# A change to a kernel

A Trainium2 kernel in raw Bass. Each change is traced through the code before it is run; then its result is given, and at the end why.

## The inputs

From the reference program:

~~~python
kernel_name = 'mk_adaln_d1_jaxref_r2_60d3a0'
~~~

The reference program's inputs, by name, type and shape:

~~~text
L0_attn_hidden_states: float32 [1, 8192, 512]
L0_attn_Wq: float32 [512, 512]
L0_attn_bq: float32 [512]
L0_attn_Wk: float32 [512, 512]
L0_attn_bk: float32 [512]
L0_attn_Wv: float32 [512, 512]
L0_attn_bv: float32 [512]
L0_attn_Wo: float32 [512, 512]
L0_attn_bo: float32 [512]
L0_ffn_Wv: float32 [512, 512]
L0_ffn_bv: float32 [512]
L0_ffn_Wg: float32 [8, 512]
L0_ffn_bg: float32 [8]
L0_ffn_Wp: float32 [8, 8, 512]
L0_ffn_alpha: float32 []
L0_ffn_g_r: float32 [8]
L0_ffn_b_r: float32 [8]
L0_ffn_g_c: float32 [8]
L0_ffn_b_c: float32 [8]
L0_ffn_W1: float32 [8, 32, 512]
L0_ffn_b1: float32 [8, 32]
L0_ffn_W2: float32 [8, 512, 32]
L0_ffn_b2: float32 [8, 512]
L0_c: float32 [1, 512]
L0_wmod: float32 [512, 3072]
~~~

## The kernel

This version passes the check below. Parts that the changes do not touch are left out, as marked.

~~~python
from contextlib import ExitStack
import concourse.bass as bass
from concourse import mybir
ALU = mybir.AluOpType
ACT = mybir.ActivationFunctionType
AX = mybir.AxisListType
F32 = mybir.dt.float32
F32R = mybir.dt.float32r
P = 128
D = 512
KB = D // P
HEADS = 16
DH = D // HEADS
E = 8
# ... lines 15 to 18 left out
C = HID + PV + E
CG = C // DH + 1
EPS = 1e-5
SMALL_LOADS = 15
WARM_UP = 10
# ... lines 24 to 30 stand in the diff
        53: ["", "o1"], 54: ["", "o2"], 55: ["", "o3"]}
PREP_STEPS = 57
MOD2_LOADS = {-1: 0, 1: 1, 6: 2, 9: 3}
def f32(ap):
    return ap.bitcast(F32)
def wait_count(eng, sem, n):
    if not isinstance(n, int) or n > 0:
        eng.wait_ge(sem, n)
def sweep_tiles(step, first, last):
    for i in range(first, last + 1):
        step(i, i % 2)
# ... lines 42 to 46 left out
def live(t, tiles):
    return not isinstance(t, int) or 0 <= t < tiles
# ... lines 49 to 56 left out
def build(nc, x, Wq, bq, Wk, bk, Wv, bv, Wo, bo, fWv, fbv, Wg, bg, Wp, alpha, g_r, b_r, g_c, b_c,
          W1, b1, W2, b2, c, wmod, out):
    T = x.shape[1] // P
    assert T % 2 == 0 and T > PREP_STEPS
    J = T // 2
    xt = x.rearrange("a (t p) d -> (a t p) d", p=P)
    ot = out.rearrange("a (t p) d -> (a t p) d", p=P)
# ... lines 64 to 69 stand in the diff
    with ctx:
        def sb(name, shape, dt=F32, stack=ctx):
            return stack.enter_context(nc.sbuf_tensor(name, shape, dt))
        def sem(name):
            return ctx.enter_context(nc.semaphore(name))
        ps = ctx.enter_context(nc.psum_tensor("ps", [P, 8, D], F32))
        ident = sb("ident", [P, P])
        headmask = sb("headmask", [P, P])
        ones = sb("ones", [P, P])
        neg_half = sb("neg_half", [P, 8])
        half = sb("half", [P, 2 * E])
        raw_v = sb("raw_v", [P, KB, D])
        bo_ga = sb("bo_ga", [P, D])
# ... lines 83 to 92 stand in the diff
        woT = raw_v
        sb_col = sb("sb_col", [P, KB])
        cb1_col = sb("cb1_col", [P, KB])
        small = sb("small", [P, 2])
        qf = sb("qf", [P, 2, D])
        out_t = qf
        xin = sb("xin", [P, 2, D])
# ... lines 100 to 102 left out
        rstd = sb("rstd", [P, 2])
        xn = sb("xn", [P, 2, D])
# ... lines 105 to 111 stand in the diff
        bf_row = sb("bf_row", [P, C])
        c_hi = sb("c_hi", [P, KB, C], F32R)
# ... lines 114 to 119 left out
        xT_hi = sb("xT_hi", [P, 2, D], F32R)
        xT_lo = sb("xT_lo", [P, 2, D], F32R)
        early = ExitStack()
        wk_hi = sb("wk_hi", [P, KB, D], F32R, early)
        wk_lo = sb("wk_lo", [P, KB, D], F32R, early)
        wq_hi = sb("wq_hi", [P, KB, D], F32R, early)
        wq_lo = sb("wq_lo", [P, KB, D], F32R, early)
# ... lines 127 to 141 left out
        wtmp = sb("wtmp", [P, 2, D], F32, early)
        catT = sb("catT", [P, KB, CG * DH], F32, early)
        acc_c = sb("acc_c", [P, C], F32, early)
        bk_row = sb("bk_row", [P, D], F32, early)
        xq = sb("xq", [P, 2, D], F32, early)
        exp_k = sb("exp_k", [P, 2, D], F32, early)
        zk = sb("zk", [P, 2, D], F32, early)
        kf = zk
        bq_row = sb("bq_row", [P, D], F32, early)
        zq = qf
        exp_q = sb("exp_q", [P, 2, D], F32, early)
# ... lines 153 to 203 left out
        ws = sb("ws", [P, P], F32, late)
        mt = [x1[:, b * D:(b + 1) * D] for b in range(KB)]
        kvm = x1[:, 4 * D:5 * D].rearrange("p (b n) -> p b n", n=P)
        late.close()
        c_in = sem("c_in")
# ... lines 209 to 225 stand in the diff
        v_in = sem("v_in")
        o_in = sem("o_in")
# ... lines 228 to 235 left out
        dve_const = sem("dve_const")
        dve_step = sem("dve_step")
# ... lines 238 to 244 stand in the diff
        m_block = sem("m_block")
        kv_cleared = sem("kv_cleared")
# ... lines 247 to 251 left out
        prep_psum = sem("prep_psum")
        prep_hi = sem("prep_hi")
        prep_taken = sem("prep_taken")
        prep_tmp = sem("prep_tmp")
        weights_ready = sem("weights_ready")
        x_in = [sem("x_in0"), sem("x_in1")]
# ... lines 258 to 261 left out
        xn_done = sem("xn_done")
        xnh_done = sem("xnh_done")
        xnl_done = sem("xnl_done")
        xTb_done = sem("xTb_done")
        xTh_done = sem("xTh_done")
        xTl_done = sem("xTl_done")
        k_psum = sem("k_psum")
# ... lines 269 to 276 left out
        q_psum = sem("q_psum")
# ... lines 278 to 348 left out
        bank_xT = ps[:, 4, :]
        bank_k, bank_q = ps[:, 6, :], ps[:, 7, :]
        bank_qaT, bank_x2T = ps[:, 4, :], ps[:, 2, :]
        def bank_y(h):
            return ps[:, h, :]
# ... lines 354 to 356 left out
        two_aT = ps[:, 4:6, 0:2 * P]
        def by_pe(j):
            return j < FIRST_TURNED or j > LAST_TURNED
        def bank_o(h):
# ... lines 361 to 373 stand in the diff
        JOB = {j: n for n, j in enumerate([j for j in JOBS if j[0] != "o" and j[:2] != "w2"])}
        SUMMED = {j: n for n, j in enumerate([j for step_jobs in PREP.values() for j in step_jobs
                                              if j[:3] == "cat" or j[:2] == "fv" or j[:1] in ("u", "v")])}
        W_TURNS = {j: n for n, j in enumerate([j for step_jobs in PREP.values() for j in step_jobs
                                               if j[:3] == "cat" or j[:2] == "w2" or j[:1] in ("o", "v")])}
        TAKE = {j: n for n, j in enumerate([j for j in JOBS if j not in SUMMED])}
        def bank(j):
            return ps[:, BANK[j], :]
        def bank_free(eng, j):
            before = [k for k in JOBS[:JOBS.index(j)] if BANK[k] == BANK[j]]
            if before and before[-1] in TAKE:
                eng.wait_ge(prep_taken, TAKE[before[-1]] + 1)
            elif before:
                eng.wait_ge(acc_step, SUMMED[before[-1]] + 1)
        HI_JOBS = (["k0", "k1", "k2", "k3", "q0", "q1", "q2", "q3"]
                   + [j for j in JOBS if j[:2] in ("fv", "w2") or j[0] == "u"] + ["g0", "g1", "g2", "g3"])
# ... lines 390 to 399 stand in the diff
            return slice(DH * i, DH * (i + 1))
        def slab(raw, b):
            return raw.rearrange("p (g j f) -> p g j f", j=KB, f=DH)[:, :, b, :]
        def groups(row):
            return row.rearrange("p (g t) -> p g t", t=DH)
        def quarters(row):
            return row.rearrange("p (j i d) -> p i j d", i=KB, j=KB)
        def natural(row):
            return row.rearrange("p (i j d) -> p i j d", i=KB, j=KB)
# ... lines 409 to 414 left out
        def _(sp):
            sp.dma_start(c_col[:, 0, :], c.rearrange("a (p b) -> p (a b)", p=P)).then_inc(c_in, 16)
            sp.dma_start(xin[:, 0, :], xt[rows(0), :]).then_inc(x_in[0], 16)
            wm = wmod.rearrange("(p b) (v n) -> p b v n", p=P, n=D)
            def quarter_load(raw, src, i, signal):
                sp.dma_start(raw[quarter(i), :].rearrange("p (g f) -> p g f", f=P),
# ... lines 421 to 437 stand in the diff
                if i == T - 2:
                    sp.wait_ge(xn_done, T)
                    bx_load(0)
                    sp.wait_ge(weights_ready, 1)
                    sp.wait_ge(q_out[0], 32)
# ... lines 443 to 448 stand in the diff
                        for q in range(KB):
                            sp.dma_start(col_in[DH * q:DH * q + 1, n, :],
                                         src.rearrange("(a n) -> a n", a=1)[:, q * P:(q + 1) * P]).then_inc(rows_in, 16)
                    for row, src in ((bo_ga, bo), (fbv_row, fbv)):
                        row_load(row[:], src, rows_in)
                if i in (4, 5, 7, 8):
                    n = (4, 5, 7, 8).index(i)
                    cols = slice(n * P, (n + 1) * P)
                    sp.dma_start(raw_cat[quarter(n), 0:E, :], W1[:, :, cols].rearrange("e i f -> i e f")).then_inc(cat_in, 16)
                    sp.dma_start(raw_cat[quarter(n), E:E + PV // DH, :],
                                 Wp[:, :, cols].rearrange("(g e) q f -> (e q) g f", g=PV // DH)).then_inc(cat_in, 16)
                    sp.dma_start(raw_cat[DH * n:DH * n + E, CG - 1, :], Wg[:, cols]).then_inc(cat_in, 16)
# ... lines 461 to 481 left out
            def q_store(i, s):
                sp.wait_ge(qf_done, i + 1)
                sp.dma_start(q_dram[rows(i), :], qf[:, s, :]).then_inc(q_out[s], 16)
            def pair_rows(j):
                return bass.ds(j * 2 * P, 2 * P)
            def bx_load(j):
                sp.dma_start(xin[:], xt[pair_rows(j), :].rearrange("(h p) d -> p h d", p=P)).then_inc(bx_in, 16)
            def q_load(j):
                wait_count(sp, q_back, 64 * j)
                for i in range(KB):
                    sp.dma_start(q_of(j)[DH * i:DH * (i + 1), :].rearrange("p (n f) -> p n f", f=P),
                                 q_dram[pair_rows(j), i * P:(i + 1) * P].rearrange("(n t) f -> t n f", t=DH)).then_inc(q_back, 16)
            def step(i, s):
                if live(i + 2, T) and not (isinstance(i, int) and i < 0):
# ... lines 496 to 503 stand in the diff
                    sp.wait_ge(xn_out[s], bounced(i + 2, s))
                    sp.wait_ge(xTb_done, i + 1)
                    for c4 in range(KB):
                        sp.dma_start(xq[DH * c4:DH * (c4 + 1), s, :].rearrange("p (g f) -> p g f", f=P),
# ... lines 508 to 514 stand in the diff
            sp.wait_ge(qz_done, 1)
            q_load(2)
# ... lines 517 to 559 left out
        def _(pool):
            steps = [0]
            def link(ins):
                steps[0] += 1
                ins.then_inc(pool_step, 1)
                pool.wait_ge(pool_step, steps[0])
# ... lines 566 to 668 left out
        def _(act):
# ... lines 670 to 674 left out
            def hi_tmp(j, dst):
                act.wait_ge(prep_tmp, TMP[j] + 1)
                nc.scalar.copy(dst, wtmp[:, TMP[j] % 2, :]).then_inc(prep_hi, 1)
            def prepare(i, n):
                for j in prep_job(i, n):
                    b = int(j[-1]) if j[-1].isdigit() else 0
                    if j in ("ga", "gb"):
                        act.wait_ge(prep_psum, JOB[j] + 1)
                        nc.scalar.copy(wtmp[:, 1, :], bank(j)).then_inc(prep_taken, 1)
                    elif j[:2] == "fv":
                        hi_tmp(j, v_hi[:, b, :])
                    elif j[:2] == "w2":
                        hi_tmp(j, w2_hi[:, b, :])
                    elif j[0] == "u":
                        hi_scaled(j, c_hi[:, b, :], cb1_col[:, b:b + 1])
# ... lines 690 to 697 stand in the diff
            def xn_high(i, s):
                act.wait_ge(xn_done, i + 1)
# ... lines 700 to 729 stand in the diff
                if live(i - 1, T) and i < T - 1:
                    q_exponential(i - 1, 1 - s)
# ... lines 732 to 734 left out
                if live(i, T):
                    act.wait_ge(zk_done, i + 1)
                    wait_count(act, kf_done, i - 1)
                    nc.scalar.activation(exp_k[:, s, :], zk[:, s, :], ACT.Relu, scale=-1.0).then_inc(rk_done, 1)
                    act.wait_ge(rk_done, i + 1)
                    nc.scalar.activation(exp_k[:, s, :], exp_k[:, s, :], ACT.Exp, scale=-1.0).then_inc(ek_done, 1)
                    act.wait_ge(kf_done, i + 1)
# ... lines 742 to 748 stand in the diff
            def x2T_high(j, h):
                t = 2 * j + h
                if j < FIRST_TURNED:
                    act.wait_ge(x2T_psum, t + 1)
                elif by_pe(j):
# ... lines 754 to 757 left out
                nc.scalar.copy(xT_hi[:, h, :], bank_x2T).then_inc(x2Th_done, 1)
# ... lines 759 to 783 left out
            def deviations(j, h):
# ... lines 785 to 787 left out
                nc.scalar.activation(neg_mean[:, h:h + 1], row_sum[:, h:h + 1], ACT.Copy,
                                     scale=-1.0 / D).then_inc(neg_mean_done, 1)
# ... lines 790 to 800 left out
            def normalised(j, h):
                act.wait_ge(shift_done, j + 1)
                dst, src = (xn[:, h, :], x1_of(j, h)) if by_pe(j) else (quarters(xn[:, h, :]), natural(x1_of(j, h)))
# ... lines 804 to 893 left out
        def _(dve):
            steps = [0]
            def link(ins):
                steps[0] += 1
                ins.then_inc(dve_step, 1)
                dve.wait_ge(dve_step, steps[0])
# ... lines 900 to 903 left out
            def statistics(i, s):
                dve.wait_ge(x_in[s], landed(i, s))
                nc.vector.bn_stats(stats[:, s, :], xin[:, s, :]).then_inc(stats_done, 1)
                dve.wait_ge(stats_done, i + 1)
            def mean_var(i, s):
                nc.vector.bn_aggr(mv[:, s, :], stats[:, s, :]).then_inc(mv_done, 1)
            def var_eps(i, s):
                dve.wait_ge(mv_done, i + 1)
                nc.vector.tensor_scalar(veps[:, s:s + 1], mv[:, s, 1:2], EPS, None, ALU.add).then_inc(veps_done, 1)
            def normed(i, s):
                dve.wait_ge(rstd_done, i + 1)
                if isinstance(i, int) and i <= 3:
                    wait_count(dve, xTb_done, i - 1)
                else:
                    dve.wait_ge(xn_out[s], bounced(i - 2, s))
                wait_count(dve, xnh_done, i - 1)
                wait_count(dve, xnl_done, i - 1)
                dst, src = (xn[:, s, :], xin[:, s, :]) if i < 2 else (quarters(xn[:, s, :]), natural(xin[:, s, :]))
                nc.vector.tensor_scalar(dst, src, mv[:, s, 0:1], rstd[:, s:s + 1],
                                        ALU.subtract, ALU.mult).then_inc(xn_done, 1)
# ... lines 924 to 938 left out
            nc.vector.tensor_tensor(c_col[:, 2, :], c_col[:, 0, :], c_col[:, 1, :], ALU.mult).then_inc(silu_done, 1)
            def full(j):
                dve.wait_ge(prep_psum, JOB[j] + 1)
            def taken_by(ins, j):
                ins.then_inc(prep_taken, 1)
                dve.wait_ge(prep_taken, TAKE[j] + 1)
            accs = [0]
            def accumulate(acc, src, col, first):
                if accs[0]:
                    dve.wait_ge(acc_step, accs[0])
                if first:
                    ins = nc.vector.tensor_scalar(acc, src, col, None, ALU.mult)
                else:
                    ins = nc.vector.scalar_tensor_tensor(out=acc, in0=src, scalar=col, in1=acc, op0=ALU.mult, op1=ALU.add)
# ... lines 953 to 997 stand in the diff
                dve.wait_ge(wmv_in[v], 16)
                if b == 0:
                    ins = nc.vector.tensor_scalar(mod2[:, v, :], wm_in[:, v % 2, b, :], c_col[:, 2, b:b + 1], None, ALU.mult)
                else:
                    dve.wait_ge(mod2_done, KB * v + b)
                    ins = nc.vector.scalar_tensor_tensor(out=mod2[:, v, :], in0=wm_in[:, v % 2, b, :],
                                                         scalar=c_col[:, 2, b:b + 1], in1=mod2[:, v, :],
                                                         op0=ALU.mult, op1=ALU.add)
                ins.then_inc(mod2_done, 1)
            def gate(j, v):
                dve.wait_ge(prep_taken, TAKE[j] + 1)
# ... lines 1009 to 1014 left out
            def scaled(i):
                for j in prep_job(i, 1):
                    if j in TMP:
# ... lines 1018 to 1020 left out
                        else:
                            bank_free(dve, j)
                            dve.wait_ge(w2_in, 16 * SMALL_LOADS)
                            nc.vector.transpose(bank(j).rearrange("p (t g) -> p g t", t=DH),
                                                groups(raw_w2[:, int(j[-1]), :])).then_inc(w_turned, 1)
                            dve.wait_ge(w_turned, W_TURNS[j] + 1)
                        nc.vector.scalar_tensor_tensor(out=wtmp[:, TMP[j] % 2, :], in0=bank(j), scalar=scalar, in1=gb,
                                                       op0=ALU.mult, op1=ALU.mult).then_inc(prep_tmp, 1)
            def tmp_low(j, lo, hi):
                dve.wait_ge(prep_tmp, TMP[j] + 1)
                dve.wait_ge(prep_hi, HI[j] + 1)
                return nc.vector.tensor_tensor(lo, wtmp[:, TMP[j] % 2, :], f32(hi), ALU.subtract)
            LOGITS = slice(HID + PV, C)
            def prepare(i, n):
                for j in prep_job(i, n):
# ... lines 1036 to 1041 stand in the diff
                        dve.wait_ge(w_turned, W_TURNS[j] + 1)
                        accumulate(acc_v[:], wvT[:, b, :], sa4_col[:, b:b + 1], b == 0)
                        continue
                    if j[:3] == "cat":
                        dve.wait_ge(cat_in, 16 * 3 * KB)
                        nc.vector.transpose(groups(catT[:, b, :]),
                                            raw_cat[:].rearrange("p g (j f) -> p g j f", f=DH)[:, :, b, :]).then_inc(w_turned, 1)
# ... lines 1049 to 1051 left out
                        nc.vector.tensor_scalar(catT[:, b, LOGITS], catT[:, b, LOGITS], small[:, 1:2], None,
                                                ALU.subtract).then_inc(cat_done, 1)
# ... lines 1054 to 1061 left out
                    if j[0] == "o":
                        bank_free(dve, j)
                        dve.wait_ge(o_in, 16 * KB)
                        nc.vector.transpose(groups(bank(j)), slab(raw_o[:], b)).then_inc(w_turned, 1)
                        dve.wait_ge(w_turned, W_TURNS[j] + 1)
                        taken_by(nc.vector.tensor_tensor(woT[:, b, :], bank(j), ga, ALU.mult), j)
                        continue
                    if j[:2] == "w2":
# ... lines 1070 to 1078 stand in the diff
                        taken_by(nc.vector.tensor_scalar(cb1_col[:], bank(j)[:, KB:2 * KB], 1.0, None, ALU.add), j)
                    elif j[:2] == "fv":
                        tmp_low(j, v_lo[:, b, :], v_hi[:, b, :])
                        accumulate(acc_fv[:], bank(j), sb_col[:, b:b + 1], b == 0)
                    elif j[0] == "u":
                        low(j, bank(j)[:, 0:C], cb1_col[:, b:b + 1], c_hi[:, b, :], c_lo[:, b, :])
                        accumulate(acc_c[:], bank(j)[:, 0:C], sb_col[:, b:b + 1], False)
                    elif j == "bc":
# ... lines 1087 to 1090 left out
                        link(nc.vector.tensor_scalar(bcat[:, LOGITS], bcat[:, LOGITS], small[:, 1:2], None, ALU.subtract))
                        taken_by(nc.vector.tensor_tensor(bf_row[:], bank(j)[:, 0:C], bcat[:], ALU.add), j)
                    elif j == "bfv":
                        taken_by(nc.vector.tensor_tensor(b2raw[:], bank(j), b2raw[:], ALU.add), j)
                        link(nc.vector.tensor_tensor(b2raw[:], b2raw[:], gb, ALU.mult))
                        for h in range(2):
                            hi, lo = slice(64 * h, 64 * h + 2 * E), slice(64 * h + 32, 64 * h + 32 + E)
# ... lines 1098 to 1111 stand in the diff
            def b2_and_value_bias():
                dve.wait_ge(w2_in, 16 * SMALL_LOADS)
                dve.wait_ge(mod2_done, 4 * KB)
                nc.vector.memset(f32(b2st[:]), 0.0)
                link(nc.vector.tensor_tensor(b2raw[:], b2raw[:], fbv_row[:], ALU.add))
            def router_constants():
# ... lines 1118 to 1123 left out
                nc.vector.tensor_copy(small[:, 0:1], bf_row[:, 0:1]).then_inc(weights_ready, 1)
            def q_biased(i, s):
                dve.wait_ge(q_psum, i + 1)
                wait_count(dve, q_out[s], landed(i, s) - 16)
                nc.vector.tensor_tensor(zq[:, s, :], bank_q, bq_row[:], ALU.add).then_inc(zq_done, 1)
            def q_feature(i, s):
                dve.wait_ge(eq_done, i + 1)
                nc.vector.scalar_tensor_tensor(out=qf[:, s, :], in0=zq[:, s, :], scalar=0.0,
                                               in1=exp_q[:, s, :], op0=ALU.max, op1=ALU.add).then_inc(qf_done, 1)
            def step(i, s):
# ... lines 1134 to 1140 stand in the diff
                    var_eps(i + 2, s)
                if live(i + 1, T) and i > 0:
# ... lines 1143 to 1147 left out
                if live(i, T):
                    dve.wait_ge(k_psum, i + 1)
                    wait_count(dve, kh_done, i - 1)
# ... lines 1151 to 1157 stand in the diff
                if ahead:
                    normed(i + 2, s)
                if live(i + 1, T) and not early_turn:
                    xT_low(i + 1, 1 - s)
                if live(i, T):
                    dve.wait_ge(ek_done, i + 1)
                    nc.vector.scalar_tensor_tensor(out=kf[:, s, :], in0=zk[:, s, :], scalar=0.0,
                                                   in1=exp_k[:, s, :], op0=ALU.max, op1=ALU.add).then_inc(kf_done, 1)
                    scaled(i)
                    dve.wait_ge(kf_done, i + 1)
                    dve.wait_ge(kh_done, i + 1)
# ... lines 1169 to 1176 stand in the diff
                    b2_and_value_bias()
                if isinstance(i, int) and i == PREP_STEPS - 1:
                    router_constants()
            sweep_tiles(step, 0, T - 1)
            g_rows, bias_row = rt[:, 1:3, :].rearrange("p k e -> p (k e)"), rt[:, 4, :]
            def over(ap, shape):
                return ap.unsqueeze(2).to_broadcast(shape)
            def denominators(j):
                dve.wait_ge(qks_done, j + 1)
                wait_count(dve, deneps_done, j)
                nc.vector.tensor_reduce(den[:].rearrange("p h n -> p (h n)"), qks[:].rearrange("p h (n d) -> p (h n) d", d=DH),
                                        AX.X, ALU.add).then_inc(den_done, 1)
# ... lines 1189 to 1452 left out
        def _(pe):
            pe.wait_ge(dve_const, 1)
            pe.wait_ge(pool_const, 1)
            def three(dst, parts, start, stop, low_ready=None, n_low=0, taken=None, between=None):
# ... lines 1457 to 1465 left out
                for n, (ah, al_, bh, bl) in enumerate(parts):
                    last = nc.tensor.matmul(dst, al_, bh, start=False, stop=stop and n == len(parts) - 1)
                return last
            def transposes(j, raw, fb):
                bank_free(pe, j)
                for n in range(KB):
                    last = nc.tensor.transpose(natural(bank(j))[:, :, n, :], raw[:, n, fb * P:(fb + 1) * P], ident[:])
# ... lines 1473 to 1480 left out
            def columns(j, col, parts):
                for b in range(KB):
                    for n, (part, pick) in enumerate(parts):
                        last = nc.tensor.matmul(bank(j)[:, col + b:col + b + 1], part[:, b * P:(b + 1) * P], pick,
# ... lines 1485 to 1487 left out
            def turn_x(t, s):
                pe.wait_ge(xn_done, t + 1)
                wait_count(pe, xTl_done, t)
                for b in range(KB):
                    last = nc.tensor.transpose(bank_xT[:, b * P:(b + 1) * P], xn[:, s, b * P:(b + 1) * P], ident[:])
                last.then_inc(xTb_done, 1)
            def turn_weight(raw, b, bank_of, done):
# ... lines 1495 to 1536 stand in the diff
                        pe.wait_ge(acc_step, SUMMED["v3"] + 1)
                        bank_free(pe, j)
                        columns(j, 0, [(acc_v[:], all_rows)]).then_inc(prep_psum, 1)
                    elif j == "sb":
                        pe.wait_ge(mod2_done, 3 * KB)
                        bank_free(pe, j)
                        columns(j, 0, [(mod2[:, 1, :], all_rows)])
                        columns(j, KB, [(mod2[:, 2, :], all_rows)]).then_inc(prep_psum, 1)
# ... lines 1545 to 1547 left out
                    elif j[0] == "u":
                        pe.wait_ge(cat_done, KB)
                        bank_free(pe, j)
                        for d in range(KB):
                            last = nc.tensor.matmul(bank(j)[:, 0:C], raw_fv[:, d, b * P:(b + 1) * P], catT[:, d, 0:C],
                                                    start=(d == 0), stop=(d == KB - 1))
                        last.then_inc(prep_psum, 1)
                    elif j == "bc":
                        pe.wait_ge(acc_step, SUMMED["u3"] + 1)
                        sum_rows(j, acc_c[:])
                    elif j == "bfv":
# ... lines 1559 to 1575 stand in the diff
                prepare(i, 1)
                if live(i, T) and i < T - 2:
                    q_product(i, s)
                if i == T - 1:
                    q_product(T - 2, 0)
            def moment(i, s):
# ... lines 1582 to 1588 stand in the diff
                    blk = slice(b * P, (b + 1) * P)
                    last = three(ps[:, b, :], [(xn_hi[:, s, blk], xn_lo[:, s, blk], k_hi[:, s, :], k_lo[:, s, :])],
                                 first, final)
                    if final:
                        last.then_inc(m_block, 1)
                if not final:
# ... lines 1595 to 1601 stand in the diff
            sweep_tiles(step, 0, T - 1)
            pe.wait_ge(ks_done, T)
# ... lines 1604 to 1606 left out
            for b in range(KB):
                blk = slice(b * P, (b + 1) * P)
                for f, ready, n in ((0, mt_dve, 1), (1, mt_act, 1), (2, mt_dve, 2), (3, mt_act, 2)):
                    pe.wait_ge(ready, n)
                    last = nc.tensor.matmul(bank("kv")[:, blk], wvT[:, f, blk], mt[f][:, blk], start=(f == 0), stop=(f == KB - 1))
            last.then_inc(prep_psum, 1)
            q_product(T - 1, 1)
            pe.wait_ge(prep_taken, TAKE["kv"] + 1)
            for b in range(KB):
                nc.tensor.matmul(bank(f"g{b}"), kvm[:, b, :], woT[:, b, :], start=True, stop=True).then_inc(prep_psum, 1)
# ... lines 1617 to 1651 left out
            def turn(dst, src, n):
                for b in range(n):
                    blk = slice(b * P, (b + 1) * P)
                    last = nc.tensor.transpose(dst[:, blk], src[:, blk], ident[:])
# ... lines 1656 to 1728 left out
~~~

## The check

Each version is built for the chip and then run in the instruction-level simulator with its race detector on. The run must end, and the outputs must be finite and agree with the reference within bounds. A version can fail by a data race, a semaphore race, a deadlock, NaN or inf, wrong values, a read of memory that it has not written, or a refusal by the build. The simulator fills memory that was never written with NaN and refuses most reads of bytes that still belong to an earlier tile.

## Change 1, to the kernel above

~~~diff
--- before.py
+++ after.py
@@ -24,7 +24,7 @@
 LATE_GAP = 9280
 SENTINEL = -3.0e38
 TAKEN = -3.3e38
-PREP = {0: ["bq", ""], 13: ["sb", ""], 17: ["gb", ""], 19: ["", "cat0"], 20: ["", "cat1"], 21: ["", "cat2"],
+PREP = {13: ["sb", ""], 17: ["gb", ""], 19: ["", "cat0"], 20: ["", "cat1"], 21: ["", "cat2"],
         22: ["", "cat3"], 24: ["", "fv0"], 25: ["u0", ""], 27: ["", "fv1"], 28: ["u1", ""], 30: ["", "fv2"], 31: ["u2", ""],
         33: ["", "fv3"], 34: ["u3", ""], 36: ["bc", ""], 38: ["", "bfv"], 40: ["", "w20"], 42: ["", "w21"],
         44: ["", "v0"], 45: ["", "v1"], 46: ["", "v2"], 47: ["", "v3"], 48: ["", "bv"], 50: ["", "ga"], 52: ["", "o0"],
@@ -64,6 +64,7 @@
     x2_dram = nc.dram_tensor("x2_scratch", [T * P, D], F32, kind="Internal").ap()
     xn_dram = nc.dram_tensor("xn_scratch", [T * P, D], F32, kind="Internal").ap()
     q_dram = nc.dram_tensor("q_scratch", [T * P, D], F32, kind="Internal").ap()
+    mod_dram = nc.dram_tensor("mod_scratch", [P, 2 * KB], F32, kind="Internal").ap()
     def rows(i):
         return bass.ds(i * P, P)
     ctx = ExitStack()
@@ -83,10 +84,8 @@
         bvp_col = sb("bvp_col", [P, KB])
         rt = sb("rt", [P, 5, E])
         al = sb("al", [P, 4])
-        mod_turn = sb("mod_turn", [P, 2, P])
-        mod_turn4 = sb("mod_turn4", [P, 2, P])
-        ca1_col = sb("ca1_col", [P, KB])
-        ca4_col = sb("ca4_col", [P, KB])
+        mod_col = sb("mod_col", [P, 2, KB])
+        mod_col4 = sb("mod_col4", [P, 2, KB])
         ks_acc = sb("ks_acc", [P, D])
         c_col = sb("c_col", [P, 3, KB])
         wvT = sb("wvT", [P, KB, D])
@@ -105,7 +104,6 @@
         first = ExitStack()
         raw_k = sb("raw_k", [P, KB, D], F32, first)
         raw_q = sb("raw_q", [P, KB, D], F32, first)
-        mod1 = sb("mod1", [P, D], F32, first)
         wm_in = sb("wm_in", [P, 2, KB, D], F32, first)
         first.close()
         acc_fv = sb("acc_fv", [P, D])
@@ -209,17 +207,15 @@
         wk_in = sem("wk_in")
         wq_in = sem("wq_in")
         silu_done = sem("silu_done")
+        mod_psum = sem("mod_psum")
+        mod_col_done = sem("mod_col_done")
+        mod_out = sem("mod_out")
+        mod4_in = sem("mod4_in")
+        xTm_done = sem("xTm_done")
         k_psum_turned = sem("k_psum_turned")
         q_psum_turned = sem("q_psum_turned")
-        k_turned = sem("k_turned")
-        q_turned = sem("q_turned")
         o_turned = sem("o_turned")
-        bias_turned = sem("bias_turned")
         w_turned = sem("w_turned")
-        ca_done = sem("ca_done")
-        sa_psum = sem("sa_psum")
-        mod1_done = sem("mod1_done")
-        rows_kept = sem("rows_kept")
         wma_in = [sem(f"wma_in{b}") for b in range(KB)]
         wmv_in = [sem(f"wmv_in{v}") for v in range(4)]
         bias_in = sem("bias_in")
@@ -238,7 +234,6 @@
         c_exp = sem("c_exp")
         al_exp = sem("al_exp")
         mod2_done = sem("mod2_done")
-        mod4_turned = sem("mod4_turned")
         acc_step = sem("acc_step")
         wlo_done = sem("wlo_done")
         cat_done = sem("cat_done")
@@ -361,13 +356,11 @@
             return ps[:, 5 + h, :]
         def bank_f(h):
             return ps[:, 3 + 4 * h, 0:C]
-        JOBS = ["sa", "bk"]
-        BANK = {"sa": 0, "bk": 2}
-        K_BANK, Q_BANK = (5, 6, 7, 2), (3, 5, 7, 4)
+        JOBS, BANK = [], {}
+        K_BANK, Q_BANK, MOD_BANK = (0, 2, 3, 5), (7, 1, 0, 2), 1
         for step_jobs in PREP.values():
             JOBS += [j for j in step_jobs if j and j[0] != "v" and j[:3] != "cat"]
             BANK.update({j: 5 for j in step_jobs if j})
-        BANK["bq"] = 3
         IN_LOOP = len(JOBS)
         JOBS += ["ks", "kv", "g0", "g1", "g2", "g3"]
         BANK.update(zip(JOBS[IN_LOOP:], (5, 6, 0, 1, 3, 4)))
@@ -390,10 +383,8 @@
         HI = {j: n for n, j in enumerate(HI_JOBS)}
         TMP_JOBS = [j for j in HI_JOBS if j[0] in "fw"]
         TMP = {j: n for n, j in enumerate(TMP_JOBS)}
-        k_turn = [exp_k[:, 0, :], exp_k[:, 1, :], zk[:, 0, :], zk[:, 1, :]]
-        q_turn = [exp_q[:, 0, :], exp_q[:, 1, :], zq[:, 0, :], zq[:, 1, :]]
-        sa1_col = mod_turn[:, 0, :].rearrange("p (j t) -> p j t", t=DH)[:, :, 0]
-        sa4_col = mod_turn4[:, 0, :].rearrange("p (j t) -> p j t", t=DH)[:, :, 0]
+        sa1_col, ca1_col = mod_col[:, 0, :], mod_col[:, 1, :]
+        sa4_col, ca4_col = mod_col4[:, 0, :], mod_col4[:, 1, :]
         fbv_col = col_turn[:, 1, :].rearrange("p (j t) -> p j t", t=DH)[:, :, 0]
         bv_col = col_turn[:, 0, :].rearrange("p (j t) -> p j t", t=DH)[:, :, 0]
         def quarter(i):
@@ -421,17 +412,24 @@
                              src[:, i * P:(i + 1) * P].rearrange("(g t) f -> t g f", t=DH)).then_inc(signal, 16)
             def row_load(row, src, signal):
                 sp.dma_start(row, src.rearrange("(a n) -> a n", a=1).to_broadcast([P, row.shape[1]])).then_inc(signal, 16)
-            sp.dma_start(raw_k[:], Wk.rearrange("(r p) f -> p r f", p=P)).then_inc(wk_in, 16)
+            def x_load(i):
+                wait_count(sp, xn_done, i - 1)
+                sp.dma_start(xin[:, i % 2, :], xt[rows(i), :]).then_inc(x_in[i % 2], 16)
             for b in range(KB):
                 sp.dma_start(wm_in[:, :, b, :], wm[:, b, 0:2, :]).then_inc(wma_in[b], 16)
-            sp.dma_start(raw_q[:], Wq.rearrange("(r p) f -> p r f", p=P)).then_inc(wq_in, 16)
-            sp.dma_start(xin[:, 1, :], xt[rows(1), :]).then_inc(x_in[1], 16)
+                if b == 1:
+                    x_load(1)
+            x_load(2)
+            for raw, src, signal in ((raw_k, Wk, wk_in), (raw_q, Wq, wq_in)):
+                for h in range(2):
+                    cols = slice(2 * h * P, 2 * (h + 1) * P)
+                    sp.dma_start(raw[:, :, cols], src.rearrange("(r p) f -> p r f", p=P)[:, :, cols]).then_inc(signal, 16)
             row_load(bk_row[:], bk, bias_in)
             row_load(bq_row[:], bq, bias_in)
             def loads(i):
                 if i in MOD2_LOADS:
                     v = MOD2_LOADS[i]
-                    sp.wait_ge(prep_psum, JOB["sa"] + 1)
+                    sp.wait_ge(mod_psum, 1)
                     if v >= 2:
                         sp.wait_ge(mod2_done, KB * (v - 1))
                     sp.dma_start(wm_in[:, v % 2, :, :], wm[:, :, v + 2, :]).then_inc(wmv_in[v], 16)
@@ -443,6 +441,16 @@
                     sp.wait_ge(q_out[1], 32)
                     q_load(0)
                     q_load(1)
+                if i == 2:
+                    sp.wait_ge(mod_col_done, 2)
+                    sp.dma_start(mod_dram, mod_col[:].rearrange("p n b -> p (n b)")).then_inc(mod_out, 16)
+                if i == 4:
+                    sp.wait_ge(mod_out, 16)
+                    for b in range(KB):
+                        for n in range(2):
+                            sp.dma_start(mod_col4[quarter(b), n, :],
+                                         mod_dram.rearrange("(j d) m -> d m j", d=DH)[:, n * KB + b, :],
+                                         allow_slow_non_contiguous=True).then_inc(mod4_in, 16)
                 if i == 3:
                     sp.wait_ge(rows_cleared, 2)
                     for n, src in enumerate((bv, fbv)):
@@ -496,8 +504,7 @@
                     sp.wait_ge(xn_done, i + 3)
                     sp.dma_start(xn_dram[rows(i + 2), :], xn[:, s, :]).then_inc(xn_out[s], 16)
                 if live(i + 4, T):
-                    wait_count(sp, xn_done, i + 3)
-                    sp.dma_start(xin[:, s, :], xt[rows(i + 4), :]).then_inc(x_in[s], 16)
+                    x_load(i + 4)
                 if live(i - 1, T) and i < T - 1:
                     q_store(i - 1, 1 - s)
                 if live(i + 2, T) and not (isinstance(i, int) and i < 0):
@@ -508,7 +515,7 @@
                                      xn_dram[rows(i + 2), c4 * P:(c4 + 1) * P].rearrange("(g t) f -> t g f", t=DH)).then_inc(xq_in[s], 16)
                 if isinstance(i, int):
                     loads(i)
-            sweep_tiles(step, -2, T - 1)
+            sweep_tiles(step, -1, T - 1)
             q_store(T - 2, 0)
             sp.wait_ge(xb_done, 1)
             bx_load(1)
@@ -690,8 +697,16 @@
                     elif j == "bc":
                         act.wait_ge(w2_in, 16 * SMALL_LOADS)
                         nc.scalar.activation(al[:, 1:2], al[:, 0:1], ACT.Exp, scale=-1.0).then_inc(al_exp, 1)
+            def modulated(i):
+                act.wait_ge(xTb_done, i + 2)
+                for b in range(KB):
+                    blk = slice(b * P, (b + 1) * P)
+                    nc.scalar.activation(bank_xT[:, blk], bank_xT[:, blk], ACT.Identity, bias=sa1_col[:, b:b + 1],
+                                         scale=ca1_col[:, b:b + 1]).then_inc(xTm_done, 1)
             def xT_high(i, s):
-                act.wait_ge(xTb_done, i + 2)
+                if i >= 0:
+                    modulated(i)
+                act.wait_ge(xTm_done, KB * (i + 2))
                 wait_count(act, xTl_done, i)
                 wait_count(act, q_psum, i)
                 nc.scalar.copy(xT_hi[:, 1 - s, :], bank_xT).then_inc(xTh_done, 1)
@@ -700,30 +715,24 @@
                 wait_count(act, m_done, i - 1)
                 wait_count(act, xnl_done, i - 1)
                 nc.scalar.copy(moved(xn_hi[:, s, :], i), kept(xn[:, s, :], i)).then_inc(xnh_done, 1)
-            def evacuate(banks, turn, b, raw_turned, done):
+            def weight_high(raw_turned, banks, b, dst):
                 act.wait_ge(raw_turned, b + 1)
-                nc.scalar.copy(turn[b], ps[:, banks[b], :]).then_inc(done, 1)
+                nc.scalar.copy(dst, ps[:, banks[b], :]).then_inc(prep_hi, 1)
             def q_exponential(i, s):
                 act.wait_ge(zq_done, i + 1)
                 wait_count(act, qf_done, i - 1)
                 nc.scalar.activation(exp_q[:, s, :], zq[:, s, :], ACT.Relu, scale=-1.0).then_inc(rq_done, 1)
                 act.wait_ge(rq_done, i + 1)
                 nc.scalar.activation(exp_q[:, s, :], exp_q[:, s, :], ACT.Exp, scale=-1.0).then_inc(eq_done, 1)
+            xn_high(0, 0)
+            xn_high(1, 1)
+            weight_high(k_psum_turned, K_BANK, 0, wk_hi[:, 0, :])
             xT_high(-1, 1)
+            for b in range(1, KB):
+                weight_high(k_psum_turned, K_BANK, b, wk_hi[:, b, :])
             for b in range(KB):
-                evacuate(K_BANK, k_turn, b, k_psum_turned, k_turned)
-            xn_high(0, 0)
-            act.wait_ge(ca_done, 1)
-            for b in range(KB):
-                act.wait_ge(k_turned, b + 1)
-                nc.scalar.activation(wk_hi[:, b, :], k_turn[b], ACT.Copy, scale=ca1_col[:, b:b + 1]).then_inc(prep_hi, 1)
-            for b in range(KB):
-                evacuate(Q_BANK, q_turn, b, q_psum_turned, q_turned)
-            for b in range(KB):
-                act.wait_ge(q_turned, b + 1)
-                nc.scalar.activation(wq_hi[:, b, :], q_turn[b], ACT.Copy, scale=ca1_col[:, b:b + 1]).then_inc(prep_hi, 1)
-            for n in range(2):
-                nc.scalar.copy(wtmp[:, n, :], ps[:, n, :]).then_inc(rows_kept, 1)
+                weight_high(q_psum_turned, Q_BANK, b, wq_hi[:, b, :])
+            act.wait_ge(mod_col_done, 2)
             def step(i, s):
                 if i == 0:
                     xT_high(i, s)
@@ -742,7 +751,7 @@
                     wait_count(act, m_done, i - 1)
                     wait_count(act, kl_done, i - 1)
                     nc.scalar.copy(k_hi[:, s, :], kf[:, s, :]).then_inc(kh_done, 1)
-                if live(i + 1, T):
+                if live(i + 1, T) and i > 0:
                     xn_high(i + 1, 1 - s)
                 prepare(i, 1)
             sweep_tiles(step, 0, T - 1)
@@ -953,45 +962,41 @@
                 ins.then_inc(acc_step, 1)
                 accs[0] += 1
             normed(0, 0)
+            statistics(1, 1)
+            mean_var(1, 1)
+            var_eps(1, 1)
+            normed(1, 1)
+            statistics(2, 0)
+            mean_var(2, 0)
+            var_eps(2, 0)
+            normed(2, 0)
             def low(j, src, col, hi, lo):
                 dve.wait_ge(prep_hi, HI[j] + 1)
                 return nc.vector.scalar_tensor_tensor(out=lo, in0=src, scalar=col, in1=f32(hi),
                                                       op0=ALU.mult, op1=ALU.subtract)
+            def weight_low(j, banks, b, hi, lo):
+                dve.wait_ge(prep_hi, HI[j] + 1)
+                nc.vector.tensor_tensor(lo, ps[:, banks[b], :], f32(hi), ALU.subtract).then_inc(wlo_done, 1)
+            dve.wait_ge(mod_psum, 1)
+            nc.vector.tensor_copy(sa1_col, ps[:, MOD_BANK, 0:KB]).then_inc(mod_col_done, 1)
+            nc.vector.tensor_scalar(ca1_col, ps[:, MOD_BANK, KB:2 * KB], 1.0, None, ALU.add).then_inc(mod_col_done, 1)
+            dve.wait_ge(mod_col_done, 2)
+            dve.wait_ge(xTb_done, 1)
+            for b in range(KB):
+                blk = slice(b * P, (b + 1) * P)
+                nc.vector.tensor_scalar(bank_xT[:, blk], bank_xT[:, blk], ca1_col[:, b:b + 1], sa1_col[:, b:b + 1],
+                                        ALU.mult, ALU.add).then_inc(xTm_done, 1)
+            def low_k(b):
+                weight_low(f"k{b}", K_BANK, b, wk_hi[:, b, :], wk_lo[:, b, :])
+            def low_q(b):
+                weight_low(f"q{b}", Q_BANK, b, wq_hi[:, b, :], wq_lo[:, b, :])
+            low_k(0)
+            low_k(1)
             xT_low(0, 0)
-            for b in range(KB):
-                dve.wait_ge(wma_in[b], 16)
-                if b == 0:
-                    ins = nc.vector.tensor_scalar(mod1[:], wm_in[:, 1, b, :], c_col[:, 2, b:b + 1], None, ALU.mult)
-                else:
-                    dve.wait_ge(mod1_done, b)
-                    ins = nc.vector.scalar_tensor_tensor(out=mod1[:], in0=wm_in[:, 1, b, :], scalar=c_col[:, 2, b:b + 1],
-                                                         in1=mod1[:], op0=ALU.mult, op1=ALU.add)
-                ins.then_inc(mod1_done, 1)
-            dve.wait_ge(sa_psum, 1)
-            for n in (0, 1):
-                if n == 1:
-                    dve.wait_ge(bias_turned, KB)
-                    taken_by(nc.vector.tensor_copy(small[:, 0:1], mod_turn[:, 0, 0:1]), "sa")
-                    full("sa")
-                for i in range(KB):
-                    last = nc.vector.transpose(groups(mod_turn[quarter(i), n, :]),
-                                               natural(ps[quarter(i), n, :])[:, :, i, :])
-                    last.then_inc(bias_turned, 1)
-                if n == 1:
-                    dve.wait_ge(bias_turned, 2 * KB)
-                    nc.vector.tensor_scalar(ca1_col[:], groups(mod_turn[:, 1, :])[:, :, 0], 1.0, None,
-                                            ALU.add).then_inc(ca_done, 1)
-            for b in range(KB):
-                low(f"k{b}", k_turn[b], ca1_col[:, b:b + 1], wk_hi[:, b, :], wk_lo[:, b, :]).then_inc(wlo_done, 1)
-            statistics(1, 1)
-            mean_var(1, 1)
-            var_eps(1, 1)
+            low_k(2)
+            low_k(3)
+            low_q(0)
             dve.wait_ge(bias_in, 32)
-            full("bk")
-            taken_by(nc.vector.tensor_tensor(bk_row[:], bank("bk"), bk_row[:], ALU.add), "bk")
-            normed(1, 1)
-            def low_q(b):
-                low(f"q{b}", q_turn[b], ca1_col[:, b:b + 1], wq_hi[:, b, :], wq_lo[:, b, :]).then_inc(wlo_done, 1)
             GA, SB, CB, GB = range(4)
             ga, gb = mod2[:, GA, :], mod2[:, GB, :]
             def modulation(v, b):
@@ -1036,6 +1041,7 @@
                     b = int(j[-1]) if j[-1].isdigit() else 0
                     if j[0] == "v":
                         dve.wait_ge(v_in, 16 * KB)
+                        dve.wait_ge(mod4_in, 32 * KB)
                         nc.vector.transpose(quarters(wvT[:, b, :]),
                                             slab(raw_v[:].rearrange("p b n -> p (b n)"), b).rearrange(
                                                 "p (i j) f -> p i j f", j=KB)).then_inc(w_turned, 1)
@@ -1070,9 +1076,7 @@
                         taken_by(tmp_low(j, w2_lo[:, b, :], w2_hi[:, b, :]), j)
                         continue
                     full(j)
-                    if j == "bq":
-                        taken_by(nc.vector.tensor_tensor(bq_row[:], bank(j), bq_row[:], ALU.add), j)
-                    elif j == "bv":
+                    if j == "bv":
                         taken_by(nc.vector.tensor_tensor(bvp_col[:], bank(j)[:, 0:KB], bv_col, ALU.add), j)
                     elif j == "sb":
                         nc.vector.tensor_copy(sb_col[:], bank(j)[:, 0:KB])
@@ -1098,14 +1102,6 @@
                             nc.vector.tensor_copy(b2st[hi, h, :], b2raw[hi, :])
                             link(nc.vector.tensor_copy(b2st[lo, h, :], b2raw[lo, :]))
                             link(nc.vector.tensor_tensor(b2st[lo, h, :], b2raw[lo, :], f32(b2st[lo, h, :]), ALU.subtract))
-            def mod_columns(n):
-                dve.wait_ge(rows_kept, 2)
-                for i in range(KB):
-                    nc.vector.transpose(mod_turn4[quarter(i), n, :],
-                                        wtmp[quarter(i), n, i * P:(i + 1) * P]).then_inc(mod4_turned, 1)
-                dve.wait_ge(mod4_turned, KB * (2 - n))
-                if n == 1:
-                    link(nc.vector.tensor_scalar(ca4_col[:], groups(mod_turn4[:, 1, :])[:, :, 0], 1.0, None, ALU.add))
             def bias_columns():
                 dve.wait_ge(rows_in, 160)
                 link(nc.vector.transpose(col_turn[:].rearrange("p n f -> p (n f)"), col_in[:].rearrange("p n f -> p (n f)")))
@@ -1134,7 +1130,7 @@
                 if live(i - 1, T) and i < T - 1:
                     q_biased(i - 1, 1 - s)
                 early_turn = i == 0
-                ahead = live(i + 2, T)
+                ahead = live(i + 2, T) and not early_turn
                 if ahead:
                     statistics(i + 2, s)
                     mean_var(i + 2, s)
@@ -1151,7 +1147,7 @@
                     wait_count(dve, ks_done, i - 1)
                     nc.vector.tensor_tensor(zk[:, s, :], bank_k, bk_row[:], ALU.add).then_inc(zk_done, 1)
                 if early_turn:
-                    for b in range(KB):
+                    for b in range(1, KB):
                         low_q(b)
                     xT_low(i + 1, 1 - s)
                 prepare(i, 0)
@@ -1169,8 +1165,6 @@
                     wait_count(dve, m_done, i - 1)
                     nc.vector.tensor_tensor(k_lo[:, s, :], kf[:, s, :], f32(k_hi[:, s, :]), ALU.subtract).then_inc(kl_done, 1)
                 prepare(i, 1)
-                if i in (2, 4):
-                    mod_columns(1 if i == 2 else 0)
                 if i == 15:
                     bias_columns()
                 if i == 35:
@@ -1495,42 +1489,53 @@
                 for n in range(KB):
                     last = nc.tensor.transpose(ps[:, bank_of[b], n * P:(n + 1) * P], raw[:, n, b * P:(b + 1) * P], ident[:])
                 last.then_inc(done, 1)
-            def bias_rows(j, turn):
-                bank_free(pe, j)
-                for b in range(KB):
-                    last = nc.tensor.matmul(bank(j), sa1_col[:, b:b + 1].to_broadcast([P, P]), turn[b],
-                                            start=(b == 0), stop=(b == KB - 1))
-                last.then_inc(prep_psum, 1)
             turn_x(0, 0)
-            pe.wait_ge(wk_in, 16)
-            for b in range(KB):
-                turn_weight(raw_k, b, K_BANK, k_psum_turned)
             pe.wait_ge(silu_done, 1)
             for b in range(KB):
                 pe.wait_ge(wma_in[b], 16)
-                last = nc.tensor.matmul(ps[:, 0, :], c_col[:, 2, b:b + 1].to_broadcast([P, P]), wm_in[:, 0, b, :],
-                                        start=(b == 0), stop=(b == KB - 1))
-            last.then_inc(sa_psum, 1)
-            pe.wait_ge(mod1_done, KB)
-            nc.tensor.matmul(ps[:, 1, :], ones[:], mod1[:], start=True, stop=True).then_inc(prep_psum, 1)
-            pe.wait_ge(wq_in, 16)
-            pe.wait_ge(k_turned, KB - 1)
-            pe.wait_ge(xTl_done, 1)
+                for n in range(2):
+                    for f in range(KB):
+                        last = nc.tensor.matmul(ps[:, MOD_BANK, n * KB + f:n * KB + f + 1], wm_in[:, n, b, f * P:(f + 1) * P],
+                                                c_col[:, 2, b:b + 1], start=(b == 0 and n == 0 and f == 0),
+                                                stop=(b == KB - 1 and n == 1 and f == KB - 1))
+            last.then_inc(mod_psum, 1)
+            def turn_k(b):
+                pe.wait_ge(wk_in, 16 * (b // 2 + 1))
+                turn_weight(raw_k, b, K_BANK, k_psum_turned)
+            def turn_q(b):
+                pe.wait_ge(wq_in, 16 * (b // 2 + 1))
+                if b == 1:
+                    pe.wait_ge(mod_col_done, 2)
+                if b >= 2:
+                    pe.wait_ge(wlo_done, b - 1)
+                turn_weight(raw_q, b, Q_BANK, q_psum_turned)
             for b in range(KB):
-                turn_weight(raw_q, b, Q_BANK, q_psum_turned)
-            pe.wait_ge(prep_taken, TAKE["sa"] + 1)
-            pe.wait_ge(k_turned, KB)
-            bias_rows("bk", k_turn)
+                turn_k(b)
+            def first_product(dst, w_hi, w_lo, n, between):
+                x_hi, x_lo = xT_hi[:, 0, :], xT_lo[:, 0, :]
+                for b in range(KB):
+                    blk = slice(b * P, (b + 1) * P)
+                    pe.wait_ge(prep_hi, n + b + 1)
+                    nc.tensor.matmul(dst, x_hi[:, blk], w_hi[:, b, :], start=(b == 0), stop=False)
+                between(0)
+                pe.wait_ge(xTl_done, 1)
+                for b in range(KB):
+                    nc.tensor.matmul(dst, x_lo[:, b * P:(b + 1) * P], w_hi[:, b, :], start=False, stop=False)
+                between(1)
+                for b in range(KB):
+                    pe.wait_ge(wlo_done, n + b + 1)
+                    last = nc.tensor.matmul(dst, x_hi[:, b * P:(b + 1) * P], w_lo[:, b, :], start=False, stop=(b == KB - 1))
+                return last
+            def half_turned(h):
+                turn_q(2 * h)
+                turn_q(2 * h + 1)
             SUMS = {"ga": 0, "gb": 3}
             def prepare(i, n):
                 for j in prep_job(i, n):
                     b = int(j[-1]) if j[-1].isdigit() else 0
                     if j[0] == "o" or j[0] == "v" or j[:3] == "cat" or j[:2] == "w2":
                         continue
-                    if j == "bq":
-                        pe.wait_ge(q_turned, KB)
-                        bias_rows(j, q_turn)
-                    elif j in SUMS:
+                    if j in SUMS:
                         pe.wait_ge(mod2_done, KB * (SUMS[j] + 1))
                         sum_rows(j, mod2[:, SUMS[j], :])
                     elif j == "bv":
@@ -1559,17 +1564,16 @@
                         pe.wait_ge(acc_step, SUMMED["u3"] + 1)
                         sum_rows(j, acc_fv[:])
             def step(i, s):
-                if live(i, T):
-                    if isinstance(i, int) and i == 0:
-                        pe.wait_ge(wlo_done, KB)
+                if i == 0:
+                    pe.wait_ge(xTh_done, 1)
+                    first_product(bank_k, wk_hi, wk_lo, 0, half_turned).then_inc(k_psum, 1)
+                    turn_x(1, 1)
+                elif live(i, T):
                     pe.wait_ge(xTh_done, i + 1)
                     wait_count(pe, zk_done, i)
                     three(bank_k, [(xT_hi[:, s, b * P:(b + 1) * P], xT_lo[:, s, b * P:(b + 1) * P],
                                     wk_hi[:, b, :], wk_lo[:, b, :]) for b in range(KB)], True, True,
                           xTl_done, i + 1).then_inc(k_psum, 1)
-                if i == 0:
-                    pe.wait_ge(q_turned, KB)
-                    turn_x(1, 1)
                 prepare(i, 0)
                 if live(i - 1, T):
                     moment(i - 1, 1 - s)
@@ -1582,7 +1586,7 @@
                 first = i == 0
                 final = i == T - 1
                 if first:
-                    pe.wait_ge(prep_taken, TAKE["bq"] + 1)
+                    pe.wait_ge(wlo_done, 2 * KB)
                 pe.wait_ge(xnl_done, i + 1)
                 pe.wait_ge(kl_done, i + 1)
                 for b in range(KB):
@@ -1595,7 +1599,9 @@
                     last.then_inc(m_done, 1)
             def q_product(i, s):
                 if i == 0:
-                    pe.wait_ge(wlo_done, 2 * KB)
+                    pe.wait_ge(wlo_done, KB + 1)
+                    first_product(bank_q, wq_hi, wq_lo, KB, lambda n: None).then_inc(q_psum, 1)
+                    return
                 wait_count(pe, zq_done, i)
                 three(bank_q, [(xT_hi[:, s, b * P:(b + 1) * P], xT_lo[:, s, b * P:(b + 1) * P],
                                 wq_hi[:, b, :], wq_lo[:, b, :]) for b in range(KB)], True, True).then_inc(q_psum, 1)
~~~

### Trace

1. The diff in order.
   - PREP drops step 0 ("bq"), and `mod_dram` [128, 8] is new.
   - `mod_col` and `mod_col4` [P,2,4] replace `mod_turn`, `mod_turn4`, `ca1_col`, `ca4_col`. `mod1` goes.
   - New semaphores are `mod_psum`, `mod_col_done`, `mod_out`, `mod4_in`, `xTm_done`; ten old ones go.
   - JOBS loses "sa", "bk", "bq". K_BANK becomes (0,2,3,5), Q_BANK (7,1,0,2), MOD_BANK 1.
   - SP: `x_load`, halved weight loads (32 per semaphore), the `mod_dram` round trip, and a sweep from -1.
   - ACT: `modulated`, `weight_high`, `xn_high` for tiles 0 and 1 up front.
   - DVE: `normed` for 0, 1, 2 up front, modulation of tile 0, `weight_low`.
   - PE: column products into bank 1, `turn_k`, `turn_q`, `first_product`.

2. Does `xin` load in order? The prologue loads tile 0, then `x_load(1)` (wait_count 0, no wait) and `x_load(2)`, which waits `xn_done >= 1`; tile 0's `normed` has then read slot 0. The step loop starts at i=-1, s=1 (-1 % 2 = 1), and calls `x_load(3)`, waiting `xn_done >= 2`. Step 0 loads tile 4 after 3. DVE supplies these in the prologue. `x_load(2)` stands before the weight loads on SP, but `normed(0)` needs only x and statistics, so no cycle forms there.

3. Does `normed(2, 0)` overwrite `xn[:,0]` early? It waits `xTb_done >= 1` (PE has turned tile 0) and `xnh_done >= 1`, `xnl_done >= 1`. ACT now issues `xn_high(0,0)` first, waiting `xn_done >= 1`; that satisfies `xnh_done >= 1`. `xnl_done` comes from a writer in an omitted part, most likely Pool, needing `xnh_done`. At step 0 the Pool's share is not printed. `xT_low`'s engine order is DVE. `normed(2)` in the old code sat in step 0 with the same waits, so the counts are already satisfiable; a Pool which does xn low after something of DVE's later prologue would hang, but no printed line says so. `xn_high(0)`'s `wait_count(act, m_done, -1)` is void.

4. PE prologue. `turn_x(0,0)` fills bank 4. The column product group writes bank 1, columns 0..7, interleaving eight accumulations with only one start at b=0,n=0,f=0. Does one start suffice? The Trainium skill's PSUM page states that `first_mm` clears bits for the whole bank on the quadrants written, and a later matmul without it overwrites where the bit is clear. M is 128, so all four quadrants clear; columns 1..7 overwrite at b=0 and add for b=1..3. Sound. Each stationary is wm_in[:,n,b,128 cols], moving is one fp32 column, output [128,1].

5. Layout: column n*4+f partition p holds value f*128+p, which matches bank_xT block f with features on partitions. `wm[:, b, 0:2, :]` rows p*4+b match `c_col` "(p b)". DVE copies columns 0:4 to `sa1_col` and 4:8 plus 1 to `ca1_col`, `mod_col_done` 2. Good.

6. Modulation of tile 0: DVE waits `mod_col_done >= 2`, `xTb_done >= 1`, and rewrites bank 4 in place, `xTm_done` 4. ACT's `xT_high(-1,1)` waits 4*(−1+2)=4, then copies into slot 1-1=0. `xT_low(0,0)` on DVE reads bank 4 after `xTh_done`. ACT's copy reads bank 4 while DVE works on bank 0. For i=0, `modulated` waits `xTb_done >= 2`, makes four ACT writes, `xTm_done` 8, equals KB*2. Other increments are ordered: DVE's 4 are all in before ACT begins the next.

7. Weights: `weight_high(k,0)` reads bank 0 after `k_psum_turned >= 1`; ACT later reads banks 2,3,5. `low_k(0)` waits `prep_hi >= HI+1` and reads the same bank after ACT. HI_JOBS order is k0..q3, unaltered. Could ACT issue a needed wait in the wrong order? ACT: xn_high(0), xn_high(1), weight_high k0, xT_high, k1..k3, q0..q3. DVE: normed 0,1,2, mod copy, modulation, low_k(0), low_k(1), xT_low, low_k 2,3, low_q(0). low_k(1) needs ACT k1, after xT_high(-1), which needs only the modulation. No cycle.

8. Q turns: turn_q(0) writes bank 7, free. turn_q(1) writes bank 1 after `mod_col_done >= 2`, whose readers are the two DVE copies. turn_q(2), bank 0, waits `wlo_done >= 1` (low_k(0), after ACT's high). turn_q(3), bank 2, waits 2. `between(0)` runs turn_q 0 and 1 before `xTl_done`; `between(1)` runs 2 and 3. The k product writes bank 6, open across transposes in other banks; zero regions are per bank, so bank 6 survives.

9. Bank 7 is also `bank_q`, the first q product. `q_product(0,0)` waits `wlo_done >= 5` (low_q(0) finished, which follows ACT's q0 copy). Good. `first_product` waits `prep_hi >= 4+b+1` and `wlo_done >= 4+b+1`. The low_q(1..3) come in DVE step 0, after `zk` waits `k_psum >= 1`; PE's k product needs wlo 1..4 only. DVE then issues low_q(1..3), needing ACT q1..q3, all in ACT's prologue. Fine.

10. DVE step 0 `xT_low(1, 1)` waits for ACT's `xT_high(0,0)`: needs `turn_x(1,1)` on PE, after the k product, with `xTl_done >= 1`. ACT's `wait_count(q_psum, 0)` is void. Closed. The slot writes xT_hi[:,1], new.

11. Moment start: `moment(0)` at PE step 1 writes banks 0..3, waiting `wlo_done >= 8`: all q and k readings over. Bank 5 (k3) is next used by "sb" at step 13, later in PE order, and `bank_free` finds no predecessor; wlo 8 was awaited before. Closed. The `JOB`, `TAKE` indices shift consistently since `prep_psum` and `prep_taken` lost the same entries: prep_psum's sa, bk, bq and taken's sa, bk, bq.

12. bk and bq: shift a enters x itself now, so W(ca x + sa) + b needs raw bk_row only; the `bias_in >= 32` wait precedes zk. `xq`, xn-side work uses unmodulated xn as before; values use `acc_v` from `sa4_col`. Users of `ca4_col` (omitted) stay shaped [P,4]: mod_col4[:,1,:] sliced `[:, b:b+1]` is legal.

13. mod_col4 semantics: old mod_turn4[quarter(i), 0, t-th] was a transpose of row block i: partition 32i+d, column j gives value 128i+32j+d. New: `mod_dram "(j d) m -> d m j"[:, n*4+b, :]` to quarter(b): partition 32b+d, column j = mod_col row 32j+d, block b, value 128b+32j+d. Identical. Element-granular but flagged. The source [32,4] and destination [32,4] agree. ca includes the +1.

14. Ordering of that trip: SP waits `mod_out >= 16` at step 4, then 8 DMAs add 128 to `mod4_in`; the v jobs wait 32*KB = 128 on DVE. ca4 readers off DVE, before or after step 44, are not printed: the removed `mod_columns` ran at steps 2 and 4 with a DVE `link`, so ca4's old order came from the DVE stream. Any ca4 use on DVE follows the v0 job's wait if later; mt (`mt_dve`, `mt_act`) at the end follows `prep_taken` or ks chains through DVE.

15. `loads(i)` at i=-1 waits `mod_psum >= 1` and overwrites wm_in slot 0. The first contents of both halves of wm_in are read by PE alone now, and the signal is on the last matmul; matmuls complete in order. DVE's old mod1 read is gone. Good. `wm_in` lies in `first`, whose bytes are reused by later tensors; their first writers are in omitted parts, and raw_q's readers finish by `q_psum_turned`.

16. Removed waits: ACT's `rows_kept` wrote wtmp; its next writer is `prep_tmp`, unaffected. `k_turn` held exp_k and zk; gone. `xn_high(i+1)` skipped at i=0, since tile 1 was done in the prologue; DVE step 0's `ahead` is off, with normed(2) done. Step 1 does statistics(3): xin slot 1, matching. The Pool's stage waits on `xn_done` only by count. A surviving reference to a removed semaphore such as `ca_done` in an omitted part cannot be seen.

17. Forecast: banks, counts and layouts close throughout. The riskiest new access is turn_q(1) writing bank 1 over the modulation columns, closed by `pe.wait_ge(mod_col_done, 2)`. The remaining doubt is the unseen Pool order for `xnl_done` and readers of `ca4_col`. The version is expected to pass.

Verdict before the run: it passes the check (chance of passing: 75 in 100).

### Result

The version failed with a semaphore race.

~~~text
SemaphoreRace: PE (I-11570) waits for semaphore $101 wk_in >= 16, which can be met by SP (I-61) (incremented it to 16) and also by SP (I-62) (incremented it to 32): on hardware the wait may pass after either.
~~~

## Trying a fix

The message says that PE's wait for `wk_in` >= 16 can be met by either of two SP loads, I-61 or I-62. The change split Wk into two column halves, and both DMAs do `.then_inc(signal, 16)` on one semaphore with no wait between them. `turn_k(0)` and `turn_k(1)` wait 16 * (b // 2 + 1) = 16, meaning the first half. The second load is ordered neither after that wait nor after the first load's completion, and partial increments of both loads can also sum to 16, so `raw_k` columns 0 to 255 may be missing. `wq_in` has the same slip in `turn_q`. Each half needs its own semaphore. Waiting for 32 would also be sound, but would give up the half-by-half start the change wants.

~~~diff
--- before.py
+++ after.py
@@ -205,6 +205,6 @@
         late.close()
         c_in = sem("c_in")
-        wk_in = sem("wk_in")
-        wq_in = sem("wq_in")
+        wk_in = [sem(f"wk_in{h}") for h in range(2)]
+        wq_in = [sem(f"wq_in{h}") for h in range(2)]
         silu_done = sem("silu_done")
         mod_psum = sem("mod_psum")
@@ -424,5 +424,5 @@
                 for h in range(2):
                     cols = slice(2 * h * P, 2 * (h + 1) * P)
-                    sp.dma_start(raw[:, :, cols], src.rearrange("(r p) f -> p r f", p=P)[:, :, cols]).then_inc(signal, 16)
+                    sp.dma_start(raw[:, :, cols], src.rearrange("(r p) f -> p r f", p=P)[:, :, cols]).then_inc(signal[h], 16)
             row_load(bk_row[:], bk, bias_in)
             row_load(bq_row[:], bq, bias_in)
@@ -1501,8 +1501,8 @@
             last.then_inc(mod_psum, 1)
             def turn_k(b):
-                pe.wait_ge(wk_in, 16 * (b // 2 + 1))
+                pe.wait_ge(wk_in[b // 2], 16)
                 turn_weight(raw_k, b, K_BANK, k_psum_turned)
             def turn_q(b):
-                pe.wait_ge(wq_in, 16 * (b // 2 + 1))
+                pe.wait_ge(wq_in[b // 2], 16)
                 if b == 1:
                     pe.wait_ge(mod_col_done, 2)
~~~

Each of the four semaphores now receives exactly one increment of 16, so a wait for 16 has only one load that can meet it. Blocks 0 and 1 read only columns of the first half, and blocks 2 and 3 only the second. Two semaphores are added where the change had removed more than it introduced, so the count should fit. The remaining risk is a fault hidden behind this one, such as an unprinted reader of `ca4_col` that nothing orders after `mod4_in`. Chance of passing: 82 in 100.

The patched version passed the check.

The pass confirms that separate semaphores for the two halves end the reported race; the patched version was not run on a chip. It cures the fault and keeps the split loads and the start of `turn_k` and `turn_q` on the first half, so it gives up nothing. The `wq_in` hunk was not tested alone. The forecast's worry about a reader of `ca4_col` was a guess at left-out lines, and no message bore it out.

## Why change 1 failed

A wait for at least a count shows that one DMA has landed only if no other DMA's increments can fill that count. The Trainium skill's DMA page asks for one semaphore per in-flight slot and reports stale partitions on trn2 when two DMAs share one: engine completions of the second can fill the count. A chip could therefore transpose stale bytes of `raw_k`. Before the change each weight had one DMA and one wait for 16.

The trace in hindsight. No step tested the weight-load semaphores. Step 1 noted "halved weight loads (32 per semaphore)", but steps 7 and 8 went straight to banks and later waits. The two `dma_start` calls on one `signal`, beside the threshold `16 * (b // 2 + 1)`, showed the fault before the run. Step 17's "banks, counts and layouts close throughout" was therefore false for the counts on `wk_in` and `wq_in`.

Step 14 accepted a shared semaphore rightly: `mod4_in` is awaited only at its full 128.

Three smaller slips did not decide the result. Step 1 says that ten old semaphores go; the diff removes eight. Step 15 says that the first writers of the tensors that reuse the bytes of `first` are in omitted parts, but `acc_fv` and `bf_row`, allocated after `first.close()`, have printed writes on DVE. Step 16 says that the next writer of `wtmp` is the one that signals `prep_tmp`, but in the "gb" job at step 17 ACT writes it earlier with `nc.scalar.copy(wtmp[:, 1, :], bank(j))`.

To carry over. When a change splits one DMA into several on one semaphore, check every wait for less than the full sum: unless the later loads' increments are ordered after that wait, or after the increments that it counts, a partial count does not say which piece landed.
